# A change to a kernel

A Trainium2 kernel in raw Bass. Each change is traced through the code before it is run; then its result is given, and at the end why.

## The inputs

From the reference program:

~~~python
kernel_name = 'mk_lm_tower_d1_tok_ids1024_r4_df337a'
~~~

The reference program's inputs, by name, type and shape:

~~~text
x: int32 [8, 512]
L0_tok_weight: float32 [8000, 256]
L0_attn_w_aq: float32 [256, 8, 128]
L0_attn_w_ak: float32 [256, 8, 128]
L0_attn_w_av: float32 [256, 8, 128]
L0_attn_w_ao: float32 [8, 128, 256]
L0_ffn_Wr: float32 [256, 8]
L0_ffn_W1: float32 [8, 256, 1024]
L0_ffn_b1: float32 [8, 1024]
L0_ffn_W2: float32 [8, 1024, 256]
L0_ffn_b2: float32 [8, 256]
~~~

## The kernel

This version passes the check below. Parts that the changes do not touch are left out, as marked.

~~~python
import concourse.bass as bass
from concourse import mybir
from concourse.alu_op_type import AluOpType as ALU
from contextlib import ExitStack
F32 = mybir.dt.float32
F32R = mybir.dt.float32r
BF16 = mybir.dt.bfloat16
I32 = mybir.dt.int32
ACT = mybir.ActivationFunctionType
AX = mybir.AxisListType
P = 128
B, T, M = 8, 512, 256
H, D = 8, 128
VOCAB = 8000
N = B * T
TB = T // P
KT = M // P
NB = N // P
E, DI, TOPK = 8, 1024, 1024
EPS = 1e-5
ROWS = [(3, 0, 0, 0), (2, 1, 0, 512), (0, 1, 384, 896), (1, 0, 0, 1024)]
P_COL = {ib: col for ib, _, _, col in ROWS}
ROW_AT = {ib: k for k, (ib, _, _, _) in enumerate(ROWS)}
P_COLS = sum((ib + 1) * P for ib in range(TB))
PT_COL = {0: 0, 1: 512, 2: 896, 3: 1152}
# ... lines 26 to 32 stand in the diff
            return ctx.enter_context(nc.sbuf_tensor(name, shape, dt))
        def sem(name):
            return ctx.enter_context(nc.semaphore(name))
        w_qkv = {k: [sb(f"w{k}_{p}", [P, KT, H * D], F32R) for p in ("hi", "lo")] for k in "qkv"}
        w_o = [sb(f"wo_{p}", [P, H, M], F32R) for p in ("hi", "lo")]
# ... lines 38 to 43 left out
        xn = h2
# ... lines 45 to 51 left out
        xT = [sb(f"xT_{p}", [P, KT, T], F32R) for p in ("hi", "lo")]
# ... lines 53 to 64 left out
        bank = [ctx.enter_context(nc.psum_tensor(f"bank{i}", [P, 512], F32)) for i in range(8)]
        proj_ps, s_ps, r_ps = bank[0:2], bank[2:4], bank[6:8]
# ... lines 67 to 73 left out
        s = {n: sem(n) for n in names} | shared
        block = ctx.enter_context(nc.Block())
        def after(eng, name, count):
            if isinstance(count, int) and count <= 0:
                return
            eng.wait_ge(s[name], count)
# ... lines 80 to 93 left out
        def _(sp):
            sp.dma_start(ids[:], a["ids"][0]).then_inc(s["ids_in"], 16)
            sp.dma_start(wraw["q"], wsrc["q"]).then_inc(s["wq_in"], 16)
            sp.dma_start(ident[:], a["ident"][:, :]).then_inc(s["tables_in"], 16)
            sp.dma_start(mask_f, a["mask"][:, :]).then_inc(s["tables_in"], 16)
            sp.dma_start(rope_t[:], a["rope"][:, :, :]).then_inc(s["tables_in"], 16)
            sp.wait_ge(s["emb_in"], 16 * TB)
            for k in "kv":
                sp.dma_start(wraw[k], wsrc[k]).then_inc(s[f"w{k}_in"], 16)
            sp.dma_start(wraw_o, a["wo"].rearrange("h d m -> d h m")).then_inc(s["wo_in"], 16)
            sp.dma_start(wr[:], a["wr"].rearrange("(t p) e -> p t e", p=P))\
                .then_inc(s["wr_in"], 16)
            def store_h2(b):
                after(sp, "r_evac", b + 1)
                sp.dma_start(out_b[:, bass.ds(b * TB, TB), :], h2[:]).then_inc(s["h2_out"], 16)
            def store_x2(b):
                after(sp, "x2_ready", TB * (b + 1))
                sp.dma_start(rows_b[:, bass.ds(b * TB, TB), 0:M], x2[:, bass.ds(b * TB, TB), :])\
                    .then_inc(s["x2_out"], 16)
            def body(b, slots, ok):
# ... lines 114 to 117 left out
                sp.dma_start(emb_res[:], emb[:]).then_inc(s["res_in"], 16)
                if len(slots) == H:
                    sp.dma_start(ids[:], a["ids"][b + 1]).then_inc(s["ids_in"], 16)
# ... lines 121 to 125 left out
        def _(pool):
# ... lines 127 to 153 left out
            def norm(b, h, ks):
                alone(pool)
                for k in ks:
                    ib, _, _, col = ROWS[k]
                    pr = prob[:, h % 2, col:col + (ib + 1) * P]
                    nc.gpsimd.tensor_scalar(pr, pr, row_inv[:, h % 2, k:k + 1], 1.0,
                                            ALU.mult, ALU.mult).then_inc(s["norm_done"], 1)
            def add(b, h, x):
# ... lines 162 to 171 left out
                nc.gpsimd.tensor_tensor(cos[:], cos[:], sin[:], ALU.add).then_inc(s[f"{x}_add"], 1)
            def low(b, h, x):
# ... lines 174 to 176 left out
                nc.gpsimd.tensor_tensor(out[1][:, h % 2, :], cos[:], out[0][:, h % 2, :].bitcast(F32),
                                        ALU.subtract).then_inc(s[f"{x}_lo"], 1)
# ... lines 179 to 205 left out
        def _(act):
            def hi_of(out, in_, name):
                nc.scalar.activation(out, in_, ACT.Copy).then_inc(s[name], 1)
# ... lines 209 to 244 left out
            def scaled(out, in_, rstd_of, shift_of, tb):
                return nc.scalar.activation(out, in_, ACT.Identity, bias=shift_of[:, tb:tb + 1],
                                            scale=rstd_of[:, tb:tb + 1])
            def normalise(b):
                after(act, "shift_done", b)
                after(act, "h2_out", 16 * (b - 1))
                after(act, "xt_tr", KT * b)
                for tb in range(TB):
                    last = scaled(xn[:, tb, :], emb[:, tb, :], rstd, shift, tb)
                last.then_inc(s["xn_ready"], 1)
            def normalise2(b):
# ... lines 256 to 258 left out
                for tb in range(TB):
                    scaled(x2[:, b * TB + tb, :], h2[:, tb, :], rstd2, shift2, tb)\
                        .then_inc(s["x2_ready"], 1)
            def v_high(b, h, i):
# ... lines 263 to 265 left out
                hi_of(v[0][:, t, :], proj_ps[i][:], "v_hi")
            for k in "qk":
                act.wait_ge(s[f"w{k}_in"], 16)
                hi_of(w_qkv[k][0][:], wraw[k], "w_hi")
            xt(0)
            act.wait_ge(s["wv_in"], 16)
            hi_of(w_qkv["v"][0][:], wraw["v"], "w_hi")
            def body(b, slots, ok):
                for h in slots:
                    n = b * H + h
                    live = ok(h) and h < H
                    if live:
                        swap(b, h)
                    if h == 5 and not (isinstance(b, int) and b == 0):
# ... lines 280 to 285 stand in the diff
                        after(act, "o_done", n - 3 + 1)
                        after(act, "out_done", n - 3)
                        hi_of(oT[0][:], o_ps[:], "o_hi")
                    if ok(h - 2):
                        t_high(b, h - 2, 0)
# ... lines 291 to 297 left out
                    if isinstance(b, int) and b == 0 and h == 0:
                        act.wait_ge(s["wo_in"], 16)
                        hi_of(w_o[0][:], wraw_o, "w_hi")
# ... lines 301 to 310 left out
        def _(dve):
            def low_of(out, in_, hi, name):
                nc.vector.tensor_tensor(out, in_, hi.bitcast(F32), ALU.subtract)\
                    .then_inc(s[name], 1)
            def stats_of(b, blocks):
                after(dve, "emb_in", (b + 1) * 16 * TB)
                for tb in blocks:
                    nc.vector.bn_stats(stats[:, tb, :], emb[:, tb, :]).then_inc(s["stats_done"], 1)
# ... lines 319 to 330 left out
            def shift_of(b):
                after(dve, "rstd_done", b + 1)
                after(dve, "xn_ready", b)
                nc.vector.scalar_tensor_tensor(shift[:], mean_var[:, :, 0], -1.0, rstd[:],
                                               ALU.mult, ALU.mult).then_inc(s["shift_done"], 1)
# ... lines 336 to 393 left out
            def shift2_of(b):
                after(dve, "rstd2_done", b + 1)
                after(dve, "x2_ready", TB * b)
                nc.vector.scalar_tensor_tensor(shift2[:], mean_var2[:, :, 0], -1.0, rstd2[:],
                                               ALU.mult, ALU.mult).then_inc(s["shift2_done"], 1)
# ... lines 399 to 403 left out
            def side_work(b, h, more, half):
                blocks = range(2 * half, 2 * half + 2)
# ... lines 406 to 421 left out
            def body(b, slots, ok):
                for h in slots:
# ... lines 424 to 444 left out
                    if ok(h - 3):
                        after(dve, "o_hi", n - 3 + 1)
                        low_of(oT[1][:], o_ps[:], oT[0][:], "o_lo")
                    if ok(h - 2):
                        t_low(b, h - 2, 0)
                    if live:
                        for i, t in enumerate(V_SLOT[h]):
                            after(dve, "v_hi", 2 * TB * b + t + 1)
                            low_of(v[1][:, t, :], proj_ps[i][:], v[0][:, t, :], "v_lo")
                    if isinstance(b, int) and b == 0 and h == 1:
                        after(dve, "w_hi", 4)
                        low_of(w_o[1][:], wraw_o, w_o[0][:], "w_lo")
# ... lines 457 to 465 left out
                    if h == 2 and ok(h - 3):
                        evacuate(b - 1)
                    if ok(h - 2):
                        t_low(b, h - 2, 1)
                        t_low(b, h - 2, 2)
# ... lines 471 to 476 stand in the diff
        def _(pe):
            PARTS = [(0, 0), (0, 1), (1, 0)]
            def products(out, pairs, start=True, stop=True):
                todo = [(l[i], r[j]) for l, r in pairs for i, j in PARTS]
                for c, (l, r) in enumerate(todo):
# ... lines 482 to 484 left out
            def xt(b):
                after(pe, "xn_ready", b + 1)
                for kt in range(KT):
                    after(pe, "k_rope" if kt else "q_swap", b * H)
                    for tb in range(TB):
                        last = nc.tensor.transpose(proj_ps[kt][:, tb * P:(tb + 1) * P],
                                                   xn[:, tb, kt * P:(kt + 1) * P], ident[:])
                    last.then_inc(s["xt_tr"], 1)
            def project(b, h, x):
                n = b * H + h
                ps = proj_ps[0 if x == "q" else 1]
                if h == 0:
                    after(pe, "xt_lo", KT * (b + 1))
# ... lines 498 to 503 left out
                products(ps[:], [([w[:, kt, h * D:(h + 1) * D] for w in w_qkv[x]],
                                  [t[:, kt, :] for t in xT]) for kt in range(KT)])\
                    .then_inc(s[f"{x}_proj"], 1)
            def values(b, h, i):
# ... lines 508 to 510 left out
                products(proj_ps[i][:], [([t[:, kt, jb * P:(jb + 1) * P] for t in xT],
                                          [w[:, kt, g * 512:(g + 1) * 512] for w in w_qkv["v"]])
                                         for kt in range(KT)]).then_inc(s["v_proj"], 1)
# ... lines 514 to 604 left out
                    if ok(h - 2):
                        turn(b, h - 2, 2)
            batches(pe, body)
LIST_A = 32
CH = TOPK // P
# ... lines 610 to 616 stand in the diff
            return ctx.enter_context(nc.sbuf_tensor(name, shape, dt))
        def ps(name, shape=(P, 512)):
            return ctx.enter_context(nc.psum_tensor(name, list(shape), F32))
        NG = NB // TB
        EB = NB // 16
        top, total_e = sb("r_top", [P, NB]), sb("r_total", [P, NB])
        logit = sb("r_logit", [P, NB, E])
        stats, mean_var = sb("r_stats", [P, TB, 6]), sb("r_mean_var", [P, TB, 2])
        rstd, neg_half = sb("r_rstd", [P, TB]), sb("r_neg_half", [P, TB])
        groups_f, groups = sb("groups_f", [P, 2, P]), sb("groups", [P, 3, P], BF16)
        expert_i, expert_f = sb("expert_i", [P, E, P // E], I32), sb("expert_f", [P, P])
        own_i, own_f = sb("own_i", [P, 1], I32), sb("own_f", [P, 1])
        x2_flat = x2[:].rearrange("p b m -> p (b m)")
# ... lines 630 to 660 left out
        place = sb("place", [P, E, NB], I32)
        place_a, place_b = sb("place_a", [P, E, NB], I32), sb("place_b", [P, E, NB], I32)
        at_a, at_b = sb("at_a", [P, E, NB], BF16), sb("at_b", [P, E, NB], BF16)
        iota_i = sb("iota_i", [P, LIST_A], I32)
        iota32 = sb("iota32", [P, LIST_A], BF16)
        blk_i = sb("blk_i", [P, NB], I32)
        blk_no = sb("blk_no", [P, NB], BF16)
        tok_i = sb("tok_i", [P, 1], I32)
        tok_no = sb("tok_no", [P, 1])
        hot_a = sb("hot_a", [P, NB, LIST_A], BF16)
        hot_b = sb("hot_b", [P, NB, 3, LIST_A], BF16)
        list_tok = sb("list_tok", [LIST_A, LIST_A])
        list_f = sb("list_f", [LIST_A, LIST_A])
        tokens = [sb(f"tokens{e}", [P, CH], I32) for e in range(E)]
        raw1, raw2 = sb("raw1", [P, KT, DI]), sb("raw2", [P, DT, M])
        w1 = [[sb(f"w1_{i}{p}", [P, KT, DI], F32R) for p in ("hi", "lo")] for i in range(2)]
        w2 = [[sb(f"w2_{i}{p}", [P, DT, M], F32R) for p in ("hi", "lo")] for i in range(2)]
        b1_rows = sb("b1_rows", [E * DT, P])
        b1 = sb("b1", [P, E * DT])
        b1_e = [sb(f"b1_e{i}", [P, DT]) for i in range(2)]
        b2 = from_x2(E * M).rearrange("p (e m) -> p e m", m=M)
        got = [from_x2(CH * ROW).rearrange("p (c m) -> p c m", m=ROW) for i in range(2)]
        gate = [sb(f"gate{i}", [P, CH]) for i in range(2)]
        xT = [[sb(f"e_xT{i}{p}", [P, KT, TOPK], F32R) for p in ("hi", "lo")] for i in range(2)]
        hid = sb("hid", [P, 2, HALF])
        hT = [sb(f"hT_{p}", [P, 4, HALF], F32R) for p in ("hi", "lo")]
        y = [sb(f"y{i}", [P, TB, M]) for i in range(2)]
# ... lines 688 to 700 stand in the diff
        block = ctx.enter_context(nc.Block())
        def after(eng, name, count):
            if isinstance(count, int) and count <= 0:
                return
            eng.wait_ge(s[name], count)
        def alone(eng):
            eng.sem_inc(s["e_apart"], 1)
        last_ps = [*y_ps[1], x_ps, l_ps]
        STEPS = 2 * DT
        RING = 4
        LAG = 2
        def experts(eng, body):
            for e in range(E):
                body(e, e % 2, e + 1 < E, e + 2 < E)
        wide_iota = iota32[:].unsqueeze(1).to_broadcast([P, NB, LIST_A])
        def spread(x, e):
            return x[:, bass.ds(e, 1), :].rearrange("p o b -> p (o b)").unsqueeze(2)\
                .to_broadcast([P, NB, LIST_A])
        first_x_ps = [x_ps, up_ps[1]]
        def hT_at(part, e, t):
            if e == E - 1 and t >= DT + RING:
                return xT[0][part][:].rearrange("p k (h n) -> p (k h) n", n=HALF)[:, t - DT - RING, :]
            return hT[part][:, t % RING, :]
        @block.sync
        def _(sp):
            def load(e):
                after(sp, "w_lo2", 2 * e)
                sp.dma_start(raw1[:], a["w1"][e].rearrange("(t p) n -> p t n", p=P))\
                    .then_inc(s["raw_in"], 16)
                sp.dma_start(raw2[:], a["w2"][e].rearrange("(t p) m -> p t m", p=P))\
                    .then_inc(s["raw_in"], 16)
            sp.dma_start(groups_f[:], a["groups"][:, :, :]).then_inc(s["c_in"], 16)
            sp.dma_start(b1_rows[:], a["b1"].rearrange("e (t p) -> (e t) p", p=P))\
                .then_inc(s["c_in"], 16)
            load(0)
# ... lines 736 to 742 stand in the diff
            sp.wait_ge(s["x2_out"], 16 * B)
            sp.dma_start(b2, a["b2"].rearrange("(o e) m -> o e m", o=1).to_broadcast([P, E, M]))\
                .then_inc(s["b2_in"], 16)
            experts(sp, lambda e, i, more, more2: load(e + 1) if more else None)
            for half in range(2):
                sp.wait_ge(s[f"added{half}"], 16 * TB * E)
        @block.gpsimd
        def _(pool):
            nc.gpsimd.memset(neg_half[:], -0.5).then_inc(s["r_const"], 1)
            nc.gpsimd.iota(expert_i[:], [[1, E], [0, P // E]], base=0, channel_multiplier=0)\
                .then_inc(s["c_const"], 1)
            nc.gpsimd.iota(tok_i[:], [[1, 1]], base=0, channel_multiplier=1)\
                .then_inc(s["c_const"], 1)
            pool.wait_ge(s["r_const"], 1)
            pool.wait_ge(s["r_aggr"], 1)
            nc.gpsimd.tensor_scalar(rstd[:], mean_var[:, :, 1], EPS, None, ALU.add)\
                .then_inc(s["r_eps"], 1)
            pool.wait_ge(s["r_eps"], 1)
            nc.gpsimd.tensor_tensor(rstd[:], rstd[:], neg_half[:], ALU.pow)\
                .then_inc(s["r_rstd"], 1)
            nc.gpsimd.iota(iota_i[:], [[1, LIST_A]], base=0, channel_multiplier=0)\
                .then_inc(s["c_const"], 1)
            nc.gpsimd.iota(blk_i[:], [[1, NB]], base=0, channel_multiplier=0)\
                .then_inc(s["c_const"], 1)
            nc.gpsimd.memset(all_ones[:], 1.0).then_inc(s["c_const"], 1)
            nc.gpsimd.memset(count_act[:, 1:2], 2.0 * P).then_inc(s["c_const"], 1)
            for c, bits in ((cand, BITS[0]), (cand_low, BITS[1])):
                for k in range(3):
                    first = (k + 1) * 4.0 ** (bits // 2 - 1)
                    nc.gpsimd.memset(c[:, k:k + 1], first if k < 2 else 1.0 - 2.0 * first)\
                        .then_inc(s["c_const"], 1)
            for r, delta in enumerate(DELTAS):
                nc.gpsimd.memset(move[:, r, 0:2], delta).then_inc(s["c_const"], 1)
                nc.gpsimd.memset(move[:, r, 2:3], -2.0 * delta).then_inc(s["c_const"], 1)
                last = r + 1 in (SWITCH, ITERATIONS)
                change = delta if last else delta - DELTAS[r + 1]
# ... lines 779 to 784 stand in the diff
                after(pool, "gate_ready", e - 1)
                alone(pool)
                for c in range(CH):
                    pool.indirect_dma_start(got[i][:, c, :], None, a["rows"][:, :],
                                            bass.IndirectOffsetOnAxis(tokens[e][:, c:c + 1], 0))\
                        .then_inc(s[f"rows_in{c // TB}{i}"], 16)
            def add(e, i, half):
                u = 2 * e + half
# ... lines 793 to 795 left out
                for c in range(TB):
                    nc.gpsimd.tensor_scalar(y[half][:, c, :], y[half][:, c, :],
                                            gate[i][:, TB * half + c:TB * half + c + 1], 1.0,
                                            ALU.mult, ALU.mult).then_inc(s["y_gated"], 1)
                if half == 0:
                    for k in range(2):
                        after(pool, f"added{k}", 16 * TB * e)
                for c in range(TB):
                    after(pool, "y_gated", TB * u + c + 1)
                    alone(pool)
                    pool.indirect_dma_start(a["out"][:, :],
                                            bass.IndirectOffsetOnAxis(
                                                tokens[e][:, TB * half + c:TB * half + c + 1], 0),
                                            y[half][:, c, :], None, compute_op=ALU.add)\
                        .then_inc(s[f"added{half}"], 16)
            pool.wait_ge(s["score_out"], 16)
            pool.wait_ge(s["h2_out"], 16 * B)
            pool.wait_ge(s["x2_out"], 16 * B)
            gather(0, 0)
            gather(1, 1)
            def body(e, i, more, more2):
                if e > 0:
                    add(e - 1, 1 - i, 1)
                if more2:
                    gather(e + 2, i)
                add(e, i, 0)
            experts(pool, body)
            for c in range(TB):
                pool.wait_ge(s["last_gated"], c + 1)
                alone(pool)
                pool.indirect_dma_start(a["out"][:, :],
                                        bass.IndirectOffsetOnAxis(
                                            tokens[E - 1][:, TB + c:TB + c + 1], 0),
                                        y[1][:, c, :], None, compute_op=ALU.add)\
                    .then_inc(s["added1"], 16)
        @block.vector
        def _(dve):
            step = [0]
            def chained(ins):
# ... lines 835 to 855 stand in the diff
            for tb in range(TB):
# ... lines 857 to 870 stand in the diff
                    nc.vector.tensor_scalar(own_i[:], tok_i[:], 4, None, ALU.logical_shift_right)
                    nc.vector.tensor_copy(tok_no[:], tok_i[:])
                    chained(nc.vector.tensor_copy(expert_f[:],
                                                  expert_i[:].rearrange("p e j -> p (e j)")))
                    chained(nc.vector.tensor_copy(own_f[:], own_i[:]))
                    chained(nc.vector.tensor_scalar(expert_f[:], expert_f[:], own_f[:, 0:1], None,
                                                    ALU.is_equal))
                    nc.vector.tensor_copy(groups[:, 0, :], expert_f[:])
# ... lines 879 to 906 stand in the diff
            def search_step(ins):
                at[0] += 1
                ins.then_inc(s["s_step"], 1)
            search_step(nc.vector.tensor_scalar(bits_hi[:], bits, 16, None, ALU.logical_shift_right))
            dve.wait_ge(s["s_step"], at[0])
            search_step(nc.vector.tensor_copy(key[:], bits_hi[:]))
            ready = [at[0]]
            def counts(r):
                c = cand_low if r == SWITCH else cand
                dve.wait_ge(s["s_step"], at[0])
                with nc.allow_low_precision(reason="counts up to 256 are exact in bfloat16"):
                    for k in range(2):
                        last = nc.vector.tensor_scalar(hits[:, k, :], key[:], c[:, k:k + 1], None,
                                                       ALU.is_ge, ALU.add,
                                                       accum_out=count_bf[:, k:k + 1])
                last.then_inc(s["counted"], 1)
                if r == 0:
                    nc.vector.tensor_scalar(bits_lo[:], bits, 0xffff, None, ALU.bitwise_and)\
                        .then_inc(s["low_bits"], 1)
                search_step(nc.vector.tensor_tensor(base3[:], c[:], back[:, r, :], ALU.add))
                dve.wait_ge(s["totalled"], r + 1)
                search_step(nc.vector.tensor_scalar(enough[:], l_ps[:, 0:3], float(TOPK), None,
                                                    ALU.is_ge, ALU.add, accum_out=steps[:]))
                dve.wait_ge(s["s_step"], at[0])
            for r in range(ITERATIONS):
                counts(r)
                if r + 1 in (SWITCH, ITERATIONS):
                    found = chosen_hi if r + 1 == SWITCH else least
                    search_step(nc.vector.tensor_tensor(found[:], steps[:], base3[:, 0:1], ALU.add))
                    dve.wait_ge(s["s_step"], at[0])
                    if r + 1 == SWITCH:
                        dve.wait_ge(s["key_parts"], 2)
                        search_step(nc.vector.tensor_scalar(chosen_hi[:], chosen_hi[:], 65536.0, None,
                                                            ALU.mult))
                        dve.wait_ge(s["s_step"], at[0])
# ... lines 942 to 948 left out
            dve.wait_ge(s["s_step"], at[0])
            assert ready == SEARCH_AT
            dve.wait_ge(s["x2_out"], 16 * B)
# ... lines 952 to 958 left out
            mark(equal, ALU.is_equal, 1).then_inc(s["counted"], 1)
            dve.wait_ge(s["counted"], ITERATIONS + 1)
# ... lines 961 to 963 left out
            dve.wait_ge(s["ranked"], 1)
# ... lines 965 to 971 left out
            nc.vector.tensor_tensor(rank[:].rearrange("p c t -> p (c t)"), before_a, before_e, ALU.add)\
                .then_inc(s["marked"], 1)
            def places(e0, e1):
# ... lines 975 to 983 left out
                nc.vector.tensor_copy(at_a[:, e0:e1, :], place_a[:, e0:e1, :])\
                    .then_inc(s["placed"], 1)
            dve.wait_ge(s["turned"], 2)
            places(0, 1)
            dve.wait_ge(s["placed"], 1)
            chain0 = 0
            def one_hots(e):
# ... lines 991 to 1001 left out
                nc.vector.tensor_tensor(hot_b[:, :, 2, :], hot_b[:, :, 0, :],
                                        blk_no[:].unsqueeze(2).to_broadcast([P, NB, LIST_A]),
                                        ALU.mult).then_inc(s["hot_ready"], 1)
            def write_list(e, i):
                after(dve, "listed", e + 1)
                nc.vector.tensor_copy(list_tok[:], l_ps[0:LIST_A, 0:LIST_A]).then_inc(s["l_chain"], 1)
# ... lines 1008 to 1020 left out
            def split_weights(e, i, which):
                raw, w = ((raw1, w1), (raw2, w2))[which]
                after(dve, "w_hi2", 2 * (e - 1) + which + 1)
                low(w[i][1][:], raw[:], w[i][0][:], "w_lo2")
            def first_bias(e, i):
                after(dve, "b1_ready", e + 1)
                after(dve, "h_hi", STEPS * (e - 1))
                nc.vector.tensor_scalar(b1_e[i][:], b1[:, bass.ds(e * DT, DT)], 1.0, None, ALU.mult)\
                    .then_inc(s["b1_ready"], 1)
            def gates(e, i):
# ... lines 1031 to 1033 left out
                nc.vector.tensor_scalar(gate[i][:],
                                        got[i][:, :, bass.ds(e + M, 1)].rearrange("p c o -> p (c o)"),
                                        1.0, None, ALU.mult).then_inc(s["gate_ready"], 1)
            def xt_low(e, i, f):
                g, kt = divmod(f, 2)
# ... lines 1039 to 1042 left out
            def results(e, half):
                u = 2 * e + half
                after(dve, "down_done", DT * (u + 1))
                dve.wait_ge(s["b2_in"], 16)
# ... lines 1047 to 1057 left out
            dve.wait_ge(s["placed"], 2)
# ... lines 1059 to 1090 left out
            after(dve, "added1", 16 * TB * (E - 1))
            for c in range(TB):
                dve.wait_ge(s["last_down"], c + 1)
                nc.vector.tensor_tensor(y[1][:, c, :], last_ps[c][:, 0:M], b2[:, E - 1, :], ALU.add)\
                    .then_inc(s["last_b2"], 1)
                dve.wait_ge(s["last_b2"], c + 1)
                nc.vector.tensor_scalar(y[1][:, c, :], y[1][:, c, :], gate[1][:, TB + c:TB + c + 1], None,
                                        ALU.mult).then_inc(s["last_gated"], 1)
        @block.scalar
        def _(act):
            def hi_of(out, in_, name):
                nc.scalar.activation(out, in_, ACT.Copy).then_inc(s[name], 1)
            def split_weights(e, i, which):
                raw, w = ((raw1, w1), (raw2, w2))[which]
                after(act, "raw_in", 32 * (e + 1))
                after(act, "down_done", STEPS * (e - 1))
                hi_of(w[i][0][:], raw[:], "w_hi2")
            def xt_high(e, i, f):
                g, kt = divmod(f, 2)
                after(act, "e_xt_tr", 4 * e + f + 1)
                after(act, "up_done", STEPS * (e - 1))
                src = first_x_ps[kt] if e == 0 and g == 0 else x_ps
                hi_of(xT[i][0][:, kt, g * HALF:(g + 1) * HALF], src[:], "e_xt_hi")
            def first_high(which, half):
                raw, w = ((raw1, w1), (raw2, w2))[which]
                n = (KT, DT)[which] // 2
                rows = slice(half * n, (half + 1) * n)
                act.wait_ge(s["raw_in"], 32)
# ... lines 1119 to 1129 stand in the diff
                    if u >= 2:
                        act.wait_ge(s["r_logits_done"], u - 1)
                    nc.scalar.activation(r_lT[u % 2], r_lT_ps[u % 2], ACT.Copy)\
# ... lines 1133 to 1140 stand in the diff
            for r in range(ITERATIONS):
                c = cand_low if r == SWITCH else cand
                act.wait_ge(s["s_step"], SEARCH_AT[r])
                with nc.allow_low_precision(reason="sums of 256 signs are exact in bfloat16"):
                    nc.scalar.activation(signs[:], key[:], ACT.Sign, bias=c[:, 2:3], scale=2.0,
                                         accum_out=count_act[:, 0:1]).then_inc(s["act_counted"], 1)
                if r == 0:
                    nc.scalar.activation(key_hi[:], bits_hi[:], ACT.Copy, scale=65536.0)\
                        .then_inc(s["key_parts"], 1)
                if r == 1:
                    act.wait_ge(s["low_bits"], 1)
                    nc.scalar.activation(key_lo[:], bits_lo[:], ACT.Copy).then_inc(s["key_parts"], 1)
            nc.scalar.activation(gelu_first[:], neg_half[:, 0:1], ACT.Gelu)
            act.wait_ge(s["l_chain"], 1)
            nc.scalar.activation(hot_b[:, :, 1, :], hot_b[:, :, 0, :], ACT.Copy, scale=tok_no[:, 0:1])\
                .then_inc(s["hot_b0"], 1)
            for f in range(2):
                xt_high(0, 0, f)
            def body(e, i, more, more2):
                after(act, "b1_ready", e + 2)
                for t in range(STEPS):
# ... lines 1162 to 1166 left out
                    bias = b1_e[i][:, t % DT:t % DT + 1]
                    after(act, "up_done", k + 1)
                    after(act, "h_lo", k - 1)
                    nc.scalar.activation(hid[:, t % 2, :], up_ps[t % 2][:], ACT.Gelu, bias=bias)
                    if e < E - 1 or t < DT + RING:
                        after(act, "down_done", k - (RING - 1))
                    nc.scalar.activation(hT_at(0, e, t), up_ps[t % 2][:], ACT.Gelu,
# ... lines 1174 to 1179 left out
        def _(pe):
            PARTS = [(0, 0), (0, 1), (1, 0)]
            def turn_score():
                for c in range(2):
                    last = nc.tensor.transpose(x_ps[:, c * P:(c + 1) * P],
                                               score[:].rearrange("p e (b c) -> p c (e b)", c=2)[:, c, :],
                                               ident[:])
                last.then_inc(s["turned"], 1)
# ... lines 1188 to 1200 stand in the diff
                                                       ident[:])
                        last.then_inc(s["r_tr"], 1)
                if 1 <= g <= NG:
# ... lines 1204 to 1228 stand in the diff
                pe.wait_ge(s["act_counted"], r + 1)
                for n in range(2):
                    nc.tensor.matmul(l_ps[:, 2:3], groups[:, 2, :], count_act[:, n:n + 1],
                                     start=n == 0, stop=n == 1)
                pe.wait_ge(s["counted"], r + 1)
                total(0, 2).then_inc(s["totalled"], 1)
            pe.wait_ge(s["counted"], ITERATIONS + 1)
            for k, terms in enumerate([((0, 0), (1, 1)), ((1, 0), (1, 1))]):
                for n, (which, col) in enumerate(terms):
                    last = nc.tensor.matmul(l_ps[:, 4 + k:5 + k], groups[:, which, :],
                                            count_bf[:, col:col + 1], start=n == 0, stop=n == 1)
            last.then_inc(s["ranked"], 1)
            pe.wait_ge(s["marked"], 1)
            for c in range(2):
                last = nc.tensor.transpose(x_ps[:, c * P:(c + 1) * P], rank[:, c, :], ident[:])
            last.then_inc(s["turned"], 1)
            def write_list(e):
                after(pe, "hot_ready", e + 1)
                after(pe, "tok_ready", e)
                for t in range(NB):
                    last = nc.tensor.matmul(l_ps[0:LIST_A, 0:2 * LIST_A], hot_a[:, t, :],
                                            hot_b[:, t, 1:3, :].rearrange("p k b -> p (k b)"),
                                            start=t == 0, stop=t == NB - 1)
                last.then_inc(s["listed"], 1)
            def turn(e, i, f):
                g, kt = divmod(f, 2)
# ... lines 1255 to 1258 left out
                out = first_x_ps[kt] if first else x_ps
                for c in range(TB):
                    last = nc.tensor.transpose(out[:, c * P:(c + 1) * P],
                                               got[i][:, TB * g + c, kt * P:(kt + 1) * P], ident[:])
                last.then_inc(s["e_xt_tr"], 1)
            def up(e, i, t):
                k = e * STEPS + t
                half, dt = divmod(t, DT)
# ... lines 1267 to 1276 left out
            def down(e, i, t):
                k = e * STEPS + t
                half, dt = divmod(t, DT)
# ... lines 1280 to 1290 left out
            pe.wait_ge(s["hot_b0"], 1)
# ... lines 1292 to 1295 left out
            def body(e, i, more, more2):
                for t in range(STEPS):
# ... lines 1298 to 1303 left out
                    if e == E - 1 and t >= DT + LAG:
# ... lines 1305 to 1316 left out
            e = E - 1
            after(pe, "y_b2", e * 4)
            for c in range(TB):
                for dt in range(DT):
                    t = DT + dt
                    if c == 0:
                        after(pe, "h_lo", e * STEPS + t + 1)
                    for n, (x, z) in enumerate(PARTS):
                        last = nc.tensor.matmul(last_ps[c][:, 0:M],
                                                hT_at(x, e, t)[:, c * P:(c + 1) * P], w2[1][z][:, dt, :],
                                                start=dt == 0 and n == 0,
                                                stop=dt == DT - 1 and n == 2)
                last.then_inc(s["last_down"], 1)
def build(nc, a):
    ctx = ExitStack()
    with ctx:
        def sb(name, shape):
            return ctx.enter_context(nc.sbuf_tensor(name, shape, F32))
# ... lines 1335 to 1345 stand in the diff
    import concourse.bacc as bacc
    from concourse.bass_utils import run_bass_kernel_spmd
    half = D // 2
    freqs = np.power(np.float32(10000.0), -np.arange(half, dtype=np.float32) / np.float32(half))
    angles = np.arange(T, dtype=np.float32)[None, :] * freqs[:, None].astype(np.float32)
# ... lines 1351 to 1353 left out
    later = i[None, :] > i[:, None]
    same = i[None, :] // NB == i[:, None] // NB
    arrays = {
# ... lines 1357 to 1360 left out
        "wr": L0_ffn_Wr, "w1": L0_ffn_W1, "b1": L0_ffn_b1, "w2": L0_ffn_W2, "b2": L0_ffn_b2,
        "rope": rope.astype(np.float32), "ident": np.eye(P, dtype=np.float32),
        "mask": np.where(later, np.float32(1e30), np.float32(0)),
        "groups": np.stack([same, same & later], 1).astype(np.float32),
# ... lines 1365 to 1370 left out
    a["rows"] = nc.dram_tensor("routed_rows", (N, ROW), F32, kind="Internal").ap()
# ... lines 1372 to 1374 left out
~~~

## The check

Each version is built for the chip and then run in the instruction-level simulator with its race detector on. The run must end, and the outputs must be finite and agree with the reference within bounds. A version can fail by a data race, a semaphore race, a deadlock, NaN or inf, wrong values, a read of memory that it has not written, or a refusal by the build. The simulator fills memory that was never written with NaN and refuses most reads of bytes that still belong to an earlier tile.

## Change 1, to the kernel above

~~~diff
--- before.py
+++ after.py
@@ -26,7 +26,7 @@
 T_FILLS = [([(2, 2), (2, 3), (3, 3)], 896), ([(0, 0), (0, 1), (0, 2), (0, 3)], 0),
            ([(1, 1), (1, 2), (1, 3)], 512)]
 V_SLOT = {0: [0, 1], 1: [2], 2: [3], 3: [4], 4: [5], 5: [6], 6: [7], 7: []}
-def build_attention(nc, a, ident, h2, x2, wr, shared):
+def build_attention(nc, a, ident, h2, x2, wr, wr_pair, shared):
     ctx = ExitStack()
     with ctx:
         def sb(name, shape, dt=F32):
@@ -280,6 +280,9 @@
                         normalise2(b - 1)
                     if len(slots) == H and h == 7:
                         normalise(b + 1)
+                    if h == 10:
+                        act.wait_ge(s["wr_in"], 16)
+                        hi_of(wr_pair[:, :, 0:E], wr[:], "wr_hi")
                     if ok(h - 1):
                         exp(b, h - 1, 0)
                     if ok(h - 3):
@@ -471,6 +474,8 @@
                     if h == 3 and not (isinstance(b, int) and b == 0):
                         aggregate2(b - 1)
                     if h == 10:
+                        after(dve, "wr_hi", 1)
+                        low_of(wr_pair[:, :, E:2 * E], wr[:], wr_pair[:, :, 0:E], "wr_lo")
                         evacuate(b)
             batches(dve, body)
         @block.tensor
@@ -610,7 +615,7 @@
 HALF = 512
 DT = DI // P
 ROW = M + E
-def build_middle(nc, a, ident, h2, x2, wr, score, score_rows, shared):
+def build_middle(nc, a, ident, h2, x2, wr_pair, score, score_rows, shared):
     ctx = ExitStack()
     with ctx:
         def sb(name, shape, dt=F32):
@@ -688,13 +693,14 @@
         up_ps = [ps("up0"), ps("up1")]
         y_ps = [[ps("y00"), ps("y01")], [ps("y10"), ps("y11")]]
         x_ps, l_ps = ps("x_ps"), ps("l_ps")
-        r_xT = [y[i][:].rearrange("p (k t) m -> p k (t m)", k=KT) for i in range(2)]
-        r_lT = [hid[0:E, i, :] for i in range(2)]
+        r_xT = [[xT[1][part][:, :, i * HALF:(i + 1) * HALF] for part in range(2)] for i in range(2)]
+        r_lT = [hid[0:2 * E, i, :] for i in range(2)]
         r_x_ps = y_ps
-        r_lT_ps = [up_ps[i][0:E, :] for i in range(2)]
-        r_l_ps = l_ps[:, 0:NB * E].rearrange("p (b e) -> p b e", e=E)
-        names = """r_tr r_copy0 r_copy1 r_logitsT r_lT r_logits_done r_step r_exp r_score r_const r_aggr r_eps
-            r_rstd c_in b2_in c_const c_step c_groups s_step counted act_counted key_parts low_bits totalled marked ranked turned b1_tr b1_ready placed hot_b0
+        r_lT_ps = [up_ps[i][0:2 * E, :] for i in range(2)]
+        r_l_ps = [bank[:, 0:2 * TB * E].rearrange("p (b k e) -> p b k e", k=2, e=E) for bank in (l_ps, x_ps)]
+        EARLY_G = 5
+        names = """r_tr r_hi r_low r_logitsT r_lT r_logits_done r_step r_exp r_score r_const r_aggr r_eps
+            r_rstd c_in b2_in c_const c_step c_groups r_joined s_step counted act_counted key_parts low_bits totalled marked ranked turned b1_tr b1_ready placed hot_b0
             w_hi0 raw_in w_hi2 w_lo2 up_done down_done h_hi h_lo e_xt_tr e_xt_hi e_xt_lo hot_ready listed
             tok_ready rows_in00 rows_in01 rows_in10 rows_in11 gate_ready y_b2 y_gated last_down last_b2 last_gated added0 added1 l_chain e_apart""".split()
         s = {n: ctx.enter_context(nc.semaphore(n)) for n in names} | shared
@@ -736,7 +742,7 @@
             sp.wait_ge(s["x2_ready"], NB)
             sp.dma_start(a["rows"].rearrange("(b p) m -> p b m", p=P)[:, NB - TB:NB, 0:M],
                          x2[:, NB - TB:NB, :]).then_inc(s["x2_out"], 16)
-            sp.wait_ge(s["r_score"], 2)
+            sp.wait_ge(s["r_score"], 4)
             sp.dma_start(a["rows"].rearrange("(b p) m -> p b m", p=P)[:, :, M:ROW],
                          score_rows[:]).then_inc(s["score_out"], 16)
             sp.wait_ge(s["r_tr"], 2 * NG)
@@ -779,6 +785,18 @@
                 for k in range(3):
                     nc.gpsimd.memset(back[:, r, k:k + 1], change * (6.0 if k == 2 else -(k + 1.0)))\
                         .then_inc(s["c_const"], 1)
+            def first_low(which, half):
+                raw, w = ((raw1, w1), (raw2, w2))[which]
+                n = (KT, DT)[which] // 2
+                rows = slice(half * n, (half + 1) * n)
+                pool.wait_ge(s["w_hi0"], 2 * which + half + 1)
+                last = nc.gpsimd.tensor_tensor(w[0][1][:, rows, :], raw[:, rows, :],
+                                               w[0][0][:, rows, :].bitcast(F32), ALU.subtract)
+                if half:
+                    last.then_inc(s["w_lo2"], 1)
+            for which in range(2):
+                for half in range(2):
+                    first_low(which, half)
             def gather(e, i):
                 after(pool, "tok_ready", e + 1)
                 after(pool, "e_xt_tr", 4 * (e - 1))
@@ -835,21 +853,37 @@
                 step[0] += 1
                 ins.then_inc(s["c_step"], 1)
                 dve.wait_ge(s["c_step"], step[0])
-            def copy_half(g):
-                dve.wait_ge(s["r_tr"], 2 * g + 2)
-                if g >= 2:
-                    dve.wait_ge(s["r_logitsT"], g - 1)
-                nc.vector.tensor_copy(r_xT[g % 2][:, 1, :], r_x_ps[g % 2][1][:])\
-                    .then_inc(s["r_copy1"], 1)
-            def first_low(which, half):
-                raw, w = ((raw1, w1), (raw2, w2))[which]
-                n = (KT, DT)[which] // 2
-                rows = slice(half * n, (half + 1) * n)
-                dve.wait_ge(s["w_hi0"], 2 * which + half + 1)
-                last = nc.vector.tensor_tensor(w[0][1][:, rows, :], raw[:, rows, :],
-                                               w[0][0][:, rows, :].bitcast(F32), ALU.subtract)
-                if half:
-                    last.then_inc(s["w_lo2"], 1)
+            def router_low(g):
+                for kt in range(KT):
+                    dve.wait_ge(s["r_hi"], KT * g + kt + 1)
+                    nc.vector.tensor_tensor(r_xT[g % 2][1][:, kt, :], r_x_ps[g % 2][kt][:],
+                                            r_xT[g % 2][0][:, kt, :].bitcast(F32), ALU.subtract)\
+                        .then_inc(s["r_low"], 1)
+            def join(g):
+                dve.wait_ge(s["r_logits_done"], g + 1)
+                blocks = slice(TB * g, TB * (g + 1))
+                nc.vector.tensor_copy(logit[:, blocks, :], r_l_ps[g % 2][:, :, 0, :])\
+                    .then_inc(s["r_joined"], 1)
+                dve.wait_ge(s["r_joined"], 2 * g + 1)
+                nc.vector.tensor_tensor(logit[:, blocks, :], logit[:, blocks, :], r_l_ps[g % 2][:, :, 1, :],
+                                        ALU.add).then_inc(s["r_joined"], 1)
+            def below_top(blocks):
+                n = blocks.stop - blocks.start
+                dve.wait_ge(s["r_joined"], 2 * blocks.stop // TB)
+                chained(nc.vector.tensor_reduce(top[:, blocks], logit[:, blocks, :], AX.X, ALU.max))
+                nc.vector.tensor_tensor(logit[:, blocks, :], logit[:, blocks, :],
+                                        top[:, blocks].unsqueeze(2).to_broadcast([P, n, E]),
+                                        ALU.subtract).then_inc(s["r_exp"], 1)
+            def scores_of(blocks):
+                n = blocks.stop - blocks.start
+                chained(nc.vector.tensor_reduce(total_e[:, blocks], logit[:, blocks, :], AX.X, ALU.add))
+                chained(nc.vector.reciprocal(total_e[:, blocks], total_e[:, blocks]))
+                share = total_e[:, blocks].unsqueeze(2).to_broadcast([P, n, E])
+                nc.vector.tensor_tensor(score[:, :, blocks].rearrange("p e b -> p b e"),
+                                        logit[:, blocks, :], share, ALU.mult).then_inc(s["r_score"], 1)
+                nc.vector.tensor_tensor(score_rows[:, blocks, :], logit[:, blocks, :], share, ALU.mult)\
+                    .then_inc(s["r_score"], 1)
+            sooner, later = slice(0, TB * EARLY_G), slice(TB * EARLY_G, NB)
             for tb in range(TB):
                 last = nc.vector.bn_stats(stats[:, tb, :], h2[:, tb, :])
             chained(last)
@@ -857,14 +891,16 @@
                 last = nc.vector.bn_aggr(mean_var[:, tb, :], stats[:, tb, :])
             last.then_inc(s["r_aggr"], 1)
             for g in range(2):
-                copy_half(g)
+                router_low(g)
             dve.wait_ge(s["r_rstd"], 1)
             for tb in range(TB):
                 nc.vector.tensor_scalar(x2[:, NB - TB + tb, :], h2[:, tb, :], mean_var[:, tb, 0:1],
                                         rstd[:, tb:tb + 1], ALU.subtract, ALU.mult)\
                     .then_inc(s["x2_ready"], 1)
             for g in range(2, NG):
-                copy_half(g)
+                router_low(g)
+                if g >= 3:
+                    join(g - 3)
                 if g == 2:
                     dve.wait_ge(s["c_in"], 32)
                     dve.wait_ge(s["c_const"], 2)
@@ -879,28 +915,22 @@
                     nc.vector.tensor_scalar(groups[:, 2, :], expert_f[:], 0.5, None, ALU.mult)
                     nc.vector.tensor_tensor(groups[:, 1, :], expert_f[:], groups_f[:, 1, :], ALU.mult)\
                         .then_inc(s["c_groups"], 1)
-                if g == 3:
-                    dve.wait_ge(s["b1_tr"], 1)
-                    nc.vector.tensor_copy(b1[:], x_ps[:, 0:E * DT]).then_inc(s["b1_ready"], 1)
                 if g == 4:
                     dve.wait_ge(s["c_const"], 12 + 5 * ITERATIONS)
                     nc.vector.tensor_copy(iota32[:], iota_i[:])
                     chained(nc.vector.tensor_copy(blk_no[:], blk_i[:]))
-                if g >= 4:
-                    first_low((g - 4) // 2, g % 2)
-            dve.wait_ge(s["r_logits_done"], NG)
-            chained(nc.vector.tensor_reduce(top[:], r_l_ps, AX.X, ALU.max))
-            nc.vector.tensor_tensor(logit[:], r_l_ps, top[:].unsqueeze(2).to_broadcast([P, NB, E]),
-                                    ALU.subtract).then_inc(s["r_exp"], 1)
-            dve.wait_ge(s["r_exp"], 2)
-            chained(nc.vector.tensor_reduce(total_e[:], logit[:], AX.X, ALU.add))
-            chained(nc.vector.reciprocal(total_e[:], total_e[:]))
-            nc.vector.tensor_tensor(score[:].rearrange("p e b -> p b e"), logit[:],
-                                    total_e[:].unsqueeze(2).to_broadcast([P, NB, E]), ALU.mult)\
-                .then_inc(s["r_score"], 1)
-            nc.vector.tensor_tensor(score_rows[:], logit[:],
-                                    total_e[:].unsqueeze(2).to_broadcast([P, NB, E]), ALU.mult)\
-                .then_inc(s["r_score"], 1)
+                if g == NG - 1:
+                    below_top(sooner)
+                    join(g - 2)
+                    dve.wait_ge(s["r_exp"], 2)
+                    scores_of(sooner)
+                    join(g - 1)
+                    join(g)
+                    below_top(later)
+            dve.wait_ge(s["r_exp"], 4)
+            scores_of(later)
+            dve.wait_ge(s["b1_tr"], 1)
+            nc.vector.tensor_copy(b1[:], up_ps[0][:, 0:E * DT]).then_inc(s["b1_ready"], 1)
             dve.wait_ge(s["turned"], 1)
             bits = x_ps[:, 0:2 * P].bitcast(I32)
             at = [0]
@@ -1119,11 +1149,15 @@
                 hi_of(w[0][0][:, rows, :], raw[:, rows, :], "w_hi0")
             for g in range(NG + 1):
                 if g < NG:
-                    act.wait_ge(s["r_tr"], 2 * g + 1)
                     if g >= 2:
                         act.wait_ge(s["r_logitsT"], g - 1)
-                    nc.scalar.activation(r_xT[g % 2][:, 0, :], r_x_ps[g % 2][0][:], ACT.Copy)\
-                        .then_inc(s["r_copy0"], 1)
+                    for kt in range(KT):
+                        act.wait_ge(s["r_tr"], KT * g + kt + 1)
+                        hi_of(r_xT[g % 2][0][:, kt, :], r_x_ps[g % 2][kt][:], "r_hi")
+                if g == NG:
+                    act.wait_ge(s["r_exp"], 1)
+                    nc.scalar.activation(logit[:, 0:TB * EARLY_G, :], logit[:, 0:TB * EARLY_G, :], ACT.Exp)\
+                        .then_inc(s["r_exp"], 1)
                 if g >= 1:
                     u = g - 1
                     act.wait_ge(s["r_logitsT"], u + 1)
@@ -1133,8 +1167,9 @@
                         .then_inc(s["r_lT"], 1)
                 if 3 <= g < 7:
                     first_high((g - 3) // 2, (g - 3) % 2)
-            act.wait_ge(s["r_exp"], 1)
-            nc.scalar.activation(logit[:], logit[:], ACT.Exp).then_inc(s["r_exp"], 1)
+            act.wait_ge(s["r_exp"], 3)
+            nc.scalar.activation(logit[:, TB * EARLY_G:NB, :], logit[:, TB * EARLY_G:NB, :], ACT.Exp)\
+                .then_inc(s["r_exp"], 1)
             act.wait_ge(s["r_const"], 1)
             act.wait_ge(s["c_const"], 12 + 5 * ITERATIONS)
             nc.scalar.activation(sign_first[:], neg_half[:, 0:1], ACT.Sign)
@@ -1188,13 +1223,12 @@
             def total(which, n):
                 return nc.tensor.matmul(l_ps[:, 0:n], groups[:, which, :], count_bf[:, 0:n],
                                         start=True, stop=True)
-            pe.wait_ge(s["wr_in"], 16)
             for g in range(NG + 2):
                 if g < NG:
                     pe.wait_ge(s["x2_ready"], TB * (g + 1))
                     for kt in range(KT):
                         if g >= 2:
-                            pe.wait_ge(s[f"r_copy{kt}"], g - 1)
+                            pe.wait_ge(s["r_low"], KT * (g - 2) + kt + 1)
                         for tb in range(TB):
                             last = nc.tensor.transpose(r_x_ps[g % 2][kt][:, tb * P:(tb + 1) * P],
                                                        x2[:, TB * g + tb, kt * P:(kt + 1) * P],
@@ -1204,25 +1238,29 @@
                     u = g - 1
                     if u >= 2:
                         pe.wait_ge(s["r_lT"], u - 1)
-                    for kt in range(KT):
-                        pe.wait_ge(s[f"r_copy{kt}"], u + 1)
-                        last = nc.tensor.matmul(r_lT_ps[u % 2], wr[:, kt, :], r_xT[u % 2][:, kt, :],
-                                                start=kt == 0, stop=kt == KT - 1)
+                    if u == 0:
+                        pe.wait_ge(s["wr_lo"], 1)
+                    for part in range(2):
+                        for kt in range(KT):
+                            pe.wait_ge(s[("r_hi", "r_low")[part]], KT * u + kt + 1)
+                            last = nc.tensor.matmul(r_lT_ps[u % 2], wr_pair[:, kt, :],
+                                                    r_xT[u % 2][part][:, kt, :],
+                                                    start=part + kt == 0, stop=part + kt == KT)
                     last.then_inc(s["r_logitsT"], 1)
                 if g >= 2:
                     u = g - 2
                     pe.wait_ge(s["r_lT"], u + 1)
+                    if u >= 2:
+                        pe.wait_ge(s["r_joined"], 2 * (u - 1))
                     for tb in range(TB):
-                        last = nc.tensor.transpose(r_l_ps[:, TB * u + tb, :],
-                                                   r_lT[u % 2][:, tb * P:(tb + 1) * P],
-                                                   ident[0:E, 0:E])
+                        last = nc.tensor.transpose(
+                            r_l_ps[u % 2][:, tb].rearrange("p k e -> p (k e)"),
+                            r_lT[u % 2][:, tb * P:(tb + 1) * P], ident[0:2 * E, 0:2 * E])
                     last.then_inc(s["r_logits_done"], 1)
-                if g == 3:
-                    pe.wait_ge(s["c_in"], 32)
-                    nc.tensor.transpose(x_ps[:, 0:E * DT], b1_rows[:], ident[0:E * DT, 0:E * DT])\
-                        .then_inc(s["b1_tr"], 1)
-            pe.wait_ge(s["b1_ready"], 1)
-            pe.wait_ge(s["r_score"], 1)
+            pe.wait_ge(s["c_in"], 32)
+            nc.tensor.transpose(up_ps[0][:, 0:E * DT], b1_rows[:], ident[0:E * DT, 0:E * DT])\
+                .then_inc(s["b1_tr"], 1)
+            pe.wait_ge(s["r_score"], 3)
             turn_score()
             pe.wait_ge(s["c_groups"], 1)
             for r in range(ITERATIONS):
@@ -1335,11 +1373,12 @@
         score, score_rows = sb("score", [P, E, NB]), sb("score_rows", [P, NB, E])
         ident = sb("ident", [P, P])
         shared = {n: ctx.enter_context(nc.semaphore(n))
-                  for n in "wr_in x2_ready h2_out x2_out score_out".split()}
+                  for n in "wr_in wr_hi wr_lo x2_ready h2_out x2_out score_out".split()}
         with (nc.sbuf_tensor("x2", [P, NB, M], F32) as x2, nc.sbuf_tensor("h2", [P, TB, M], F32) as h2,
-              nc.sbuf_tensor("wr", [P, KT, E], F32) as wr):
-            build_attention(nc, a, ident, h2, x2, wr, shared)
-            build_middle(nc, a, ident, h2, x2, wr, score, score_rows, shared)
+              nc.sbuf_tensor("wr", [P, KT, E], F32) as wr,
+              nc.sbuf_tensor("wr_pair", [P, KT, 2 * E], F32R) as wr_pair):
+            build_attention(nc, a, ident, h2, x2, wr, wr_pair, shared)
+            build_middle(nc, a, ident, h2, x2, wr_pair, score, score_rows, shared)
 def kernel(x, L0_tok_weight, L0_attn_w_aq, L0_attn_w_ak, L0_attn_w_av, L0_attn_w_ao,
            L0_ffn_Wr, L0_ffn_W1, L0_ffn_b1, L0_ffn_W2, L0_ffn_b2):
     import numpy as np
~~~

### Trace

**Step 1. Inventory, in diff order.**
- Attention signature: gains `wr_pair`.
- Attention ACT, `h == 10`: waits `wr_in`, writes `wr_pair[:, :, 0:E]`, increments `wr_hi`.
- Attention DVE, `h == 10`: waits `wr_hi`, writes `wr_pair[:, :, E:2E]`, increments `wr_lo`.
- Middle views: `r_xT` moves from `y` to `xT[1]` (F32R, hi and lo). `r_lT` and `r_lT_ps` grow to 16 rows. `r_l_ps` becomes two banks, `l_ps` and `x_ps`. Semaphores `r_hi`, `r_low`, `r_joined` are new.
- SP: `r_score` wait becomes 4.
- Pool: takes over `first_low`, with its `w_hi0` waits and `w_lo2` increments.
- DVE: `router_low`, `join`, `below_top`, `scores_of`; b1 is read from `up_ps[0]`, after the loop.
- ACT: two hi copies per group; Exp split at block 20.
- PE: four F32R matmuls per group, 16-wide transposes, b1 transpose after the loop, the `b1_ready` and `wr_in` waits removed.
- `build`: shared `wr_hi wr_lo`, and `wr_pair` [P, 2, 16] F32R.

**Step 2. `wr_pair`.** Is every byte written before PE reads it? ACT waits `wr_in` 16 and writes columns 0:8. DVE does `after(dve, "wr_hi", 1)` and writes 8:16. PE at `u == 0` waits `wr_lo` 1, which follows both writes. `h == 10` already guards the last `evacuate(b)`, and slots of length H stop at 7, so each increment happens once. ACT's wait is on a DMA issued at the start, so DVE cannot be stuck behind it. The growth is 128 bytes per partition; the SBUF total cannot be formed.

**Step 3. Matmul group.** `start=part + kt == 0` holds only for (0,0). `stop=part + kt == KT` holds only for (1,1), sum 2. The stationary operand is [128,16], the moving one [128,512], both F32R; the output is 16 partitions by one 2 KiB bank. Rows 0:8 collect w_hi times (x_hi + x_lo), rows 8:16 the w_lo products. `join` adds k=0 and k=1, giving all four products. The values are right up to splitting residue.

**Step 4. Life of `r_xT`.** Group 0: ACT waits `r_tr` 1, 2 and makes `r_hi` 1, 2; DVE then makes `r_low` 1, 2 from the same PSUM banks. Can g=2 overwrite what u=0 still reads? ACT waits `r_logitsT` 1 before the hi copy, and DVE's `r_hi` 5, 6 waits inherit that. Group 7 waits `r_logitsT` 6, which is u=5, the same slot. Expert 1's hi writes need `e_xt_tr` of at least 5, incremented by PE after the router loop. The lo writer's waits are in left-out lines.

**Step 5. Banks of `y_ps`.** ACT reads bank kt before `r_hi`, DVE only after it, so the two never share the bank. PE at g=2 waits `r_low` 1 for kt 0 and 2 for kt 1; at g=7 it waits 11 and 12. Each is the last reader of that bank. The same-bank collision the Trainium skill's "PSUM — Partial Sum Buffer" describes is excluded here.

**Step 6. Banks of `r_l_ps`.** Each block takes 16 columns, four blocks take 64. u=2 writes `l_ps` after `r_joined` 2, which is join(0) complete. u=7 writes `x_ps` after `r_joined` 12, join(5) complete. `join` reads one PSUM input with one SBUF input in its add. The copy-to-add read on the same engine is guarded by `r_joined` 2g+1. The transpose takes [16,128] with `ident[0:16, 0:16]`, so the shapes agree.

**Step 7. Deadlock in the tail?** DVE at g=7 needs `r_hi` 16, from ACT g=7, which needs `r_tr` 16 from the first part of PE g=7 and `r_logitsT` 6 from PE g=6. join(4) needs `r_logits_done` 5, from PE g=6, whose `r_joined` 6 came from DVE g=5. `below_top(sooner)` waits 2*20//4 = 10, met by join(4), and gives `r_exp` 1. join(5) needs done 6 from PE g=7, which needs `r_joined` 8 from DVE g=6 and `r_lT` 6 from ACT g=6. ACT g=8 waits `r_exp` 1 before copying u=7. Its predecessor, u=6, needs `r_logitsT` 7 from PE g=7, whose `r_low` 14 is DVE g=6. So ACT reaches Exp and gives 2. DVE then scores 0:20; join(6) needs done 7 from PE g=8 (`r_lT` 7, `r_joined` 10). join(7) needs done 8 from PE g=9 (`r_lT` 8, `r_joined` 12). No cycle appears.

**Step 8. Early trips.** DVE g=3 does join(0): done 1 comes from PE g=2 with `r_lT` 1 from ACT g=1. At g=5, PE u=3 waits `r_joined` 4, from join(1) at DVE g=4, needing done 2 from PE g=3. Group 7 of x2 is written by DVE after `router_low(1)` and before g=2, so `x2_ready` 32 arrives.

**Step 9. `r_exp`, `r_score`.** Increments alternate DVE 1, ACT 2, DVE 3, ACT 4, and each one follows a wait on the previous. Could ACT's Exp of blocks 0:20 meet join(5)? That writes 20:24, disjoint. `r_score` order is score, rows, score, rows: PE's 3 means all of `score`, SP's 4 means both halves of `score_rows`. The reduce, reciprocal and multiply chain waits on `c_step` each time.

**Step 10. b1 in `up_ps[0]`.** The last reader of that bank was ACT's copy of u=6. PE has passed `r_lT` 8, so it may write. DVE waits `b1_tr`, which PE gives before waiting on `r_score` 3, so no cycle. With `pe.wait_ge(s["b1_ready"], 1)` gone, what stops expert `up` from overwriting the bank under DVE? PE waits `counted` 1, incremented by DVE instructions later than the b1 copy in a strict FIFO. Previously b1 used `x_ps`; now `turn_score` there follows join(7) through `r_score` 3.

**Step 11. `first_low` on Pool.** Operands are SBUF only, legal for GpSimd. It stands after every `c_const` memset and `r_rstd`, so nothing DVE or ACT need early lies behind it. `w_hi0` reaches 4 from ACT g=3..6. Half 0 has no increment: as "GPSIMD Engine Reference" says, an instruction completes only when all eight cores are done, and each core finishes its share of N before N+1. Thus half 1's completion covers half 0. `w_lo2` gets 2; `load(1)` waits 2 before overwriting raw1. DVE's later `w_lo2` increments follow `w_hi2`, which ACT gives after `raw_in` 64, so the two sources are ordered.

**Step 12. Precision.** Selection by threshold could flip on a near tie. The split keeps all four products, and attention upstream keeps only three, so the added error should be small beside existing error. This is a residual risk, not a finding.

**Step 13. Forecast.** No printed line yields a fault. The riskiest new access is the reuse of `x_ps` and `l_ps` by alternating groups, closed by `pe.wait_ge(s["r_joined"], 2 * (u - 1))`; next is `up_ps[0]` after b1, closed by `pe.wait_ge(s["counted"], r + 1)`. The version is expected to pass, with residual doubt over left-out lines and near-tie routing.

Verdict before the run: it passes the check (chance of passing: 85 in 100).

### Result

The version passed the check. It also gave the right result on a Trainium2 chip.

## Why change 1 passed

A near version failed with a data race:

~~~text
PsumBankConflict: PSUM bank conflict (core 0): DVE READ(l_ps) and the earlier PE WRITE(l_ps) both use PSUM bank 7, partitions 0-31, and nothing orders them: the earlier instruction is PE instruction #4212 and engine DVE is only synchronized with PE instructions through #4204.
Prior Instruction I-13917 :  PE Matmult out=[dt.float32@l_ps_set+112:[[512, 128], [1, 16]]] in=[dt.float32@ident_set:[[128, 16], [1, 16]], dt.float32@hid_set+896:[[1024, 16], [1, 128]]] start_tensor_calc=True stop_tensor_calc=True is_transpose=True tile_size=(32, 128) tile_position=(0, 0)  update:S[r_logits_done]++1
[cut]
~~~

From that version to this one:

~~~diff
--- before.py
+++ after.py
@@ -698,5 +698,5 @@
         r_x_ps = y_ps
         r_lT_ps = [up_ps[i][0:2 * E, :] for i in range(2)]
-        r_l_ps = l_ps[:].rearrange("p (b k e) -> p b k e", k=2, e=E)
+        r_l_ps = [bank[:, 0:2 * TB * E].rearrange("p (b k e) -> p b k e", k=2, e=E) for bank in (l_ps, x_ps)]
         EARLY_G = 5
         names = """r_tr r_hi r_low r_logitsT r_lT r_logits_done r_step r_exp r_score r_const r_aggr r_eps
@@ -863,8 +863,8 @@
                 dve.wait_ge(s["r_logits_done"], g + 1)
                 blocks = slice(TB * g, TB * (g + 1))
-                nc.vector.tensor_copy(logit[:, blocks, :], r_l_ps[:, blocks, 0, :])\
+                nc.vector.tensor_copy(logit[:, blocks, :], r_l_ps[g % 2][:, :, 0, :])\
                     .then_inc(s["r_joined"], 1)
                 dve.wait_ge(s["r_joined"], 2 * g + 1)
-                nc.vector.tensor_tensor(logit[:, blocks, :], logit[:, blocks, :], r_l_ps[:, blocks, 1, :],
+                nc.vector.tensor_tensor(logit[:, blocks, :], logit[:, blocks, :], r_l_ps[g % 2][:, :, 1, :],
                                         ALU.add).then_inc(s["r_joined"], 1)
             def below_top(blocks):
@@ -916,7 +916,4 @@
                     nc.vector.tensor_tensor(groups[:, 1, :], expert_f[:], groups_f[:, 1, :], ALU.mult)\
                         .then_inc(s["c_groups"], 1)
-                if g == 3:
-                    dve.wait_ge(s["b1_tr"], 1)
-                    nc.vector.tensor_copy(b1[:], x_ps[:, 0:E * DT]).then_inc(s["b1_ready"], 1)
                 if g == 4:
                     dve.wait_ge(s["c_const"], 12 + 5 * ITERATIONS)
@@ -933,4 +930,6 @@
             dve.wait_ge(s["r_exp"], 4)
             scores_of(later)
+            dve.wait_ge(s["b1_tr"], 1)
+            nc.vector.tensor_copy(b1[:], up_ps[0][:, 0:E * DT]).then_inc(s["b1_ready"], 1)
             dve.wait_ge(s["turned"], 1)
             bits = x_ps[:, 0:2 * P].bitcast(I32)
@@ -1252,14 +1251,14 @@
                     u = g - 2
                     pe.wait_ge(s["r_lT"], u + 1)
+                    if u >= 2:
+                        pe.wait_ge(s["r_joined"], 2 * (u - 1))
                     for tb in range(TB):
                         last = nc.tensor.transpose(
-                            r_l_ps[:, TB * u + tb].rearrange("p k e -> p (k e)"),
+                            r_l_ps[u % 2][:, tb].rearrange("p k e -> p (k e)"),
                             r_lT[u % 2][:, tb * P:(tb + 1) * P], ident[0:2 * E, 0:2 * E])
                     last.then_inc(s["r_logits_done"], 1)
-                if g == 3:
-                    pe.wait_ge(s["c_in"], 32)
-                    nc.tensor.transpose(x_ps[:, 0:E * DT], b1_rows[:], ident[0:E * DT, 0:E * DT])\
-                        .then_inc(s["b1_tr"], 1)
-            pe.wait_ge(s["b1_ready"], 1)
+            pe.wait_ge(s["c_in"], 32)
+            nc.tensor.transpose(up_ps[0][:, 0:E * DT], b1_rows[:], ident[0:E * DT, 0:E * DT])\
+                .then_inc(s["b1_tr"], 1)
             pe.wait_ge(s["r_score"], 3)
             turn_score()
~~~

The delicate place is PE writing logits for one group while DVE's `join` still reads those of another. The printed code alternates banks, `r_l_ps[g % 2]` over `(l_ps, x_ps)`. While `join(0)` reads `l_ps`, the u=1 transposes go to `x_ps`. The next writer of `l_ps` is u=2, and `pe.wait_ge(s["r_joined"], 2 * (u - 1))` makes it wait for 2, both instructions of `join(0)`. At u=7 the wait is 12, the end of `join(5)`.

The near version kept every group in `l_ps` with disjoint columns and had no such wait. The message names the PE write at `l_ps_set+112`, which is 16 * 7: block 7, so u=1, tb=3. Its input `hid_set+896` is 512 + 384, the same slot and block. That instruction raises `r_logits_done` to 2. The DVE read is not printed in full; it is likely `join(0)`, which waits only for 1. The columns do not overlap, yet the PSUM page's rule is by bank and quadrant, not by address, and the message applies the same rule.

Taking `x_ps` as the second bank also required moving the b1 transpose from there to `up_ps[0]` after the loop. `pe.wait_ge(s["r_score"], 3)` then keeps `turn_score` behind `join(7)`. The chip gave the right result.

The trace in hindsight. The forecast was right. Step 6 decided it, with u=2 behind `r_joined` 2 and u=7 behind 12; both recount correctly. It did not say that the neighbouring group u=1 lands in `x_ps`, which is the conflict the near version hit. Step 10 is thin: the body of `up` is left out. Step 4 leaves the expert lo writer to unseen lines, and step 12 is a judgement on precision. The passing run settles these for the check's inputs, including the near-tie doubt and the tail without a cycle.

To carry over. When a change lets one engine read finished columns of a PSUM bank while TensorE goes on to the next group, check by bank and quadrant rather than by column: the next group needs another bank or quadrant, or a wait on the reader, and the return to the first bank and quadrant needs a wait on its last reader.
